# A change to a kernel

A Trainium2 kernel in raw Bass. Each change is traced through the code before it is run; then its result is given, and at the end why.

## The inputs

From the reference program:

~~~python
kernel_name = 'mk_seq_preln_d1_jaxref_r8_a8cc95'
~~~

The reference program's inputs, by name, type and shape:

~~~text
L0_attn_x: float32 [1, 2048, 256]
L0_attn_w_qkv: float32 [384, 256]
L0_attn_w_proj: float32 [256, 256]
L0_attn_q_gain: float32 [16]
L0_ffn_w_router: float32 [256, 8]
L0_ffn_w1: float32 [8, 256, 176]
L0_ffn_w2: float32 [8, 176, 256]
L0_ffn_w3: float32 [8, 256, 176]
L0_ffn_ws1: float32 [256, 352]
L0_ffn_ws2: float32 [352, 256]
L0_ffn_ws3: float32 [256, 352]
~~~

## The kernel

This version passes the check below. Parts that the changes do not touch are left out, as marked.

~~~python
from contextlib import ExitStack
import numpy as np
import concourse.bass as bass
from concourse import mybir
ALU = mybir.AluOpType
ACT = mybir.ActivationFunctionType
AX = mybir.AxisListType.X
F32 = mybir.dt.float32
F32R = mybir.dt.float32r
BF16 = mybir.dt.bfloat16
I32 = mybir.dt.int32
P = 128
T = 2048
D = 256
KD = D // P
NT = T // P
CH = 512
TPC = CH // P
NC = T // CH
NH, NKV, HD = 16, 4, 16
HPG = NH // NKV
QKV = (NH + 2 * NKV) * HD
# ... lines 23 to 26 left out
GROUP = 128
E, F, FS = 8, 176, 352
FH = F // 2
UP = 2 * F
SH = -(-FS // P)
FLAT = NC * SH
# ... lines 33 to 40 stand in the diff
LN_EPS = 1e-05
SCALE = HD ** -0.5
SMALL_STEPS = 11
EXP_LOW, EXP_HIGH = -80.0, 70.0
NPB = 4
NSB = 3
LAG = 2
UNITS = [(j, kt) for j in range(NC) for kt in range(TPC * (j + 1))]
NU = len(UNITS)
LAST_OF = [max(u for u, (c, _) in enumerate(UNITS) if c == j) for j in range(NC)]
# ... lines 51 to 53 left out
Q_PARTS, K_PARTS = (HI, LO, HI), (HI, HI, LO)
MOVES = 2 * len(Q_PARTS) + len(K_PARTS)
K_BY_ACT = 2
PIECES = [("shared", k) for k in range(KD)] + [("shared down",)]
# ... lines 58 to 69 stand in the diff
LAST_GROUP = {
    1: [("out", 1, 3)], 4: [("out", 0, 0)], 5: [("step", 0, 0)], 6: [("step", 1, 0)], 8: [("step", 2, 0)],
    9: [("step", 3, 0)], 12: [("out", 0, 1)], 14: [("step", 4, 0)], 15: [("step", 5, 0)], 16: [("step", 0, 1)],
    17: [("step", 1, 1)], 18: [("step", 6, 0)], 19: [("step", 2, 1)], 20: [("step", 3, 1)], 22: [("step", 7, 0)],
    24: [("out", 0, 2)], 26: [("step", 4, 1)], 27: [("step", 5, 1)], 28: [("step", 0, 2)], 29: [("step", 1, 2)],
    30: [("step", 6, 1)], 31: [("step", 2, 2)], 32: [("step", 3, 2)], 34: [("step", 7, 1)], 39: [("step", 4, 2)],
}
STEPS = 8
AFTER = {
    (0, 0): [("out", 0, 3), ("step", 5, 2)], (1, 0): [("step", 0, 3), ("step", 1, 3), ("step", 6, 2)],
    (2, 0): [("step", 2, 3), ("step", 3, 3)], (4, 0): [("step", 4, 3), ("step", 5, 3)],
    (5, 0): [("step", 7, 2), ("step", 6, 3)], (6, 1): [("step", 7, 3)],
# ... lines 82 to 93 stand in the diff
def moved(g, c):
# ... lines 95 to 101 stand in the diff
    return P if m < SH - 1 else FS - (SH - 1) * P
def first_col(u):
    j, kt = UNITS[u]
    return max(0, kt - TPC * j) * P
# ... lines 106 to 108 left out
def build(nc, x, w_qkv, w_proj, q_gain, w_router, w1, w2, w3, ws1, ws2_in, ws3, rope_cos, rope_sin, out):
    x_t = x.rearrange("a (t p) d -> (a p) t d", p=P)
    out_t = out.rearrange("a (t p) d -> (a p) t d", p=P)
    with ExitStack() as ctx:
        def sb(name, shape, dt, where=ctx):
            return where.enter_context(nc.sbuf_tensor(name, shape, dt))
        def sem(name):
            return ctx.enter_context(nc.semaphore(name))
# ... lines 117 to 122 left out
        levels = sb("levels", [P, NT], F32)
        numbers = sb("numbers", [P, TILES], F32)
        bases = sb("bases", [P, E], F32)
# ... lines 126 to 128 left out
        stats = sb("stats", [P, NT, 6], F32)
        y_scale = sb("y_scale", [P, NT], F32)
        sc = sb("sc", [P, 4, TPC, E], F32)
        sel_b = sb("sel_b", [P, TPC + 1, E], BF16)
        choice = sb("choice", [P, 2, TPC, E], F32)
        picked = sb("picked", [P, 2, TPC, E], F32)
        cw = sb("cw", [P, 3, TPC], F32)
# ... lines 136 to 141 stand in the diff
        tile_r = sb("tile_r", [P, TILES], I32)
        mv = sb("mv", [P, NT, 2], F32)
        sm = sb("sm", [P, 5, NT * HS], F32)
        x_aff = sb("x_aff", [P, 2, NT], F32)
        y_sb = sb("y_sb", [P, NT, D], F32)
        v_sb = sb("v_sb", [P, NT, VW], F32)
# ... lines 148 to 151 left out
        qk = sb("qk", [P, 2, PAIRS + 1, T], F32R, attn)
# ... lines 153 to 159 left out
        xs_3 = sb("xs_3", [P, 2, TPC, ROW], F32, tail)
# ... lines 161 to 166 left out
        sb("hold_xs_3", [P, 2 * TPC * ROW - 8 * P * KD], F32, last)
# ... lines 168 to 170 left out
        xs_0 = sb("xs_0", [P, 2, TPC, ROW], F32, last)
        cmp_ = sb("cmp_", [P, 2, TPC, E, E], F32, last)
        xs_1 = sb("xs_1", [P, 2, TPC, ROW], F32, last)
        last.close()
        moe = ExitStack()
        xg = sb("xg", [P, NXG, ROW], F32, moe)
# ... lines 177 to 182 left out
        sb("hold_parity", [P, (PAIRS + 1) * T], F32)
        prep = ExitStack()
        qkv = sb("qkv", [P, NT, QKV], F32, prep)
        over = ExitStack()
        x_sb = sb("x_sb", [P, NT, D], F32, over)
        over.close()
        qT = sb("qT", [P, 2, T], F32R, prep)
        wk_a = sb("wk_a", [P, NT, HS, HD], F32, prep)
        wk_b = sb("wk_b", [P, NT, HS + 1, HD], F32, prep)
        wk_c = sb("wk_c", [P, NT, HS, HD], F32, prep)
        split = ExitStack()
# ... lines 194 to 206 stand in the diff
        shift = sb("shift", [P, NH], F32, prep)
        small_w = sb("small_w", [P, 3, NH], F32, prep)
        shift_rows = sb("shift_rows", [P, NH, HD], F32, prep)
# ... lines 210 to 216 stand in the diff
        yfin = sb("yfin", [P, NC, 2, TPC, D], F32, over_w13)
        over_w13.close()
        w13 = sb("w13", [P, 2, KD, E, UP], F32R)
        ws = sb("ws", [P, 2, KD, 2, FS], F32R)
# ... lines 221 to 231 left out
        ld_raw = [sem(f"ld_raw{i}") for i in range(NRAW)]
        split_done = sem("split_done")
        split_step = sem("split_step")
        st_parts = [sem(f"st_parts{i}") for i in range(NSPLIT)]
# ... lines 236 to 240 left out
        consts = sem("consts")
# ... lines 242 to 267 left out
        s_ready = sem("s_ready")
# ... lines 269 to 280 left out
        zeroed = sem("zeroed")
        copied_pool = sem("copied_pool")
        copied_act = sem("copied_act")
        padded = sem("padded")
# ... lines 285 to 287 left out
        sil_ready = sem("sil_ready")
        hid_ready = sem("hid_ready")
        hid_hi_ready = sem("hid_hi_ready")
        hid_lo_pool = sem("hid_lo_pool")
# ... lines 292 to 297 stand in the diff
        xt_psum = sem("xt_psum")
        xt_hi_ready = sem("xt_hi_ready")
        xt_lo_ready = sem("xt_lo_ready")
        up_psum = sem("up_psum")
# ... lines 302 to 306 left out
        y_psum = sem("y_psum")
        yl_ready = sem("yl_ready")
        yo_ready = sem("yo_ready")
        landed = [sem(f"landed{i}") for i in range(NYO)]
# ... lines 311 to 321 stand in the diff
            for n, part in enumerate(Q_PARTS):
                if part == want:
                    queue.dma_start(qk_f[n:P:4, (g + 1) % 2, hf, cs],
                                    qT_f[2 * HD * hf:2 * HD * (hf + 1), part, cs]).then_inc(done, 16)
# ... lines 326 to 330 left out
        def step_use(n, j):
            return X_LAST + ORDER.index(("step", n, j)) + 1
# ... lines 333 to 337 left out
        def weight_parts(n, size):
            wb = (part1[:], wb_proj[:])[n]
# ... lines 340 to 342 left out
        def pieces_of(n):
            kind, *at = PIECES[n]
            if kind == "shared":
# ... lines 346 to 349 left out
            if kind == "shared down":
                return [(shared_rows(m), m * D, (D,), ws2_in[m * P:m * P + shared_rows(m), :],
                         [ws2_d[0:shared_rows(m), part, m, :] for part in range(2)]) for m in range(SH)]
            if kind == "up":
# ... lines 354 to 365 left out
        def raw_loaded(n):
            return 16 * sum(len(pieces_of(m)) for m in range(n % NRAW, n + 1, NRAW))
        def parts_stored(n):
            return 16 * 2 * sum(len(pieces_of(m)) for m in range(n % NSPLIT, n + 1, NSPLIT))
# ... lines 370 to 375 left out
        def _(sp):
# ... lines 377 to 385 left out
            def move_shifts(g):
                for hf in range(2):
                    half, row = divmod((2 * g + hf) * 2 * HD, P)
                    sp.dma_start(qk_f[3:P:4, (g + 1) % 2, hf, :].rearrange("p (a c) -> p a c", c=P),
                                 shT_f[row:row + 2 * HD, half, :].unsqueeze(1).broadcast_to([2 * HD, T // P, P])
                                 ).then_inc(ld_qk[0], 16)
            def move(g, c):
                if g == 0 and c == 0:
                    move_shifts(g)
                for want, ready, at in ((HI, hi_taken, NC * g + c + 1), (LO, x_free, round_use(g, c))):
                    sp.wait_ge(ready, at)
                    for hf in range(2):
                        move_q(sp, g, c, hf, want, ld_qk[c])
                    if g > 0 or c >= K_BY_ACT:
# ... lines 400 to 409 stand in the diff
                for r, at, shape, src, _ in pieces_of(n):
                    sp.dma_start(shaped(raw[0:r, n % NRAW, at:at + size_of(shape)], shape), src
                                 ).then_inc(ld_raw[n % NRAW], 16)
            def store_parts(n):
                sp.wait_ge(split_done, n + 1)
                for r, at, shape, _, to in pieces_of(n):
# ... lines 416 to 463 stand in the diff
            for c in range(NC):
                sp.wait_ge(ld_qk[c], moved(NKV - 1, c))
            sp.dma_start(ws[:].bitcast(F32), ws_d).then_inc(ld_ws, 16)
# ... lines 467 to 472 left out
                sp.dma_start(w13[:, part].bitcast(F32), w13_d[:, part]).then_inc(ld_w13, 16)
            for j in range(2, NC):
                sp.wait_ge(x_free, step_use(3, j - 1))
                sp.dma_start(res[:], x_t[:, j * TPC:(j + 1) * TPC, :]).then_inc(ld_res, 16)
# ... lines 477 to 482 stand in the diff
                row = nc.sync.value_load(tile_r[0:1, i:i + 1], min_val=0, max_val=ROWS - P)
                if i >= NXG:
                    last_use = i - NXG
                    sp.wait_ge(landed[last_use % NYO], 16 * (last_use // NYO + 1))
                sp.dma_start(xg[:, i % NXG, :], rows_d[bass.ds(row, P), :]).then_inc(ld_xg[i % NXG], 16)
            for b in range(NYO):
                sp.wait_ge(landed[b], 16 * len(range(b, TILES, NYO)))
            for c in range(NC):
                for w in range(2):
                    sp.dma_start(yfin[:, c, w], pair_d[w * T + c * CH:w * T + (c + 1) * CH, :].rearrange(
# ... lines 493 to 498 left out
        def _(pool):
            nc.gpsimd.memset(ident[:], 0.0).then_inc(consts, 1)
            nc.gpsimd.memset(ident_b[:], 0.0).then_inc(consts, 1)
            for t in (below, upto, before_b, ones_b):
                nc.gpsimd.memset(t[:], 1.0).then_inc(consts, 1)
            for t in (v_sb, sel_b, pads, shift_rows):
                nc.gpsimd.memset(t[:], 0.0).then_inc(consts, 1)
            pool.wait_ge(consts, 10)
            nc.gpsimd.memset(v_sb[:, :, HD:HD + 1], 1.0).then_inc(consts, 1)
            for t in (ident, ident_b):
                nc.gpsimd.affine_select(out=t[:], in_=t[:], compare_op=ALU.not_equal, fill=1.0, base=0,
                                        pattern=[[-1, P]], channel_multiplier=1).then_inc(consts, 1)
            for t, keep in ((below, ALU.is_gt), (upto, ALU.is_ge)):
                nc.gpsimd.affine_select(out=t[:], in_=t[:], compare_op=keep, fill=0.0, base=0,
                                        pattern=[[1, E], [-1, E]], channel_multiplier=0).then_inc(consts, 1)
# ... lines 514 to 521 stand in the diff
                pool.wait_ge(consts, numbered + 3)
                numbered += 2
            assert numbered == CONSTS - 2
            nc.gpsimd.tensor_copy(reach[:], bases[:]).then_inc(consts, 1)
# ... lines 526 to 533 left out
            small(G.tensor_scalar(bound, gain[:], float(HD), 0.0, ALU.mult, ALU.max))
            small(G.tensor_scalar(minus, gain[:], -float(HD), 0.0, ALU.mult, ALU.max))
            small(G.tensor_tensor(bound, bound, minus, ALU.add))
            small(G.tensor_scalar(over, bound, -2.0, (EXP_HIGH - EXP_LOW) / SCALE, ALU.mult, ALU.add))
            small(G.tensor_scalar(over, over, 0.0, -1.0, ALU.max, ALU.mult))
            small(G.tensor_scalar(over, over, EXP_HIGH / SCALE, 0.0, ALU.add, ALU.max))
# ... lines 540 to 544 left out
            assert steps["n"] == SMALL_STEPS
# ... lines 546 to 548 left out
            for c in range(1, NC):
                for t in range(TPC * c, TPC * (c + 1)):
                    ins = nc.gpsimd.tensor_scalar(x_sb[:, t, :], x_sb[:, t, :], x_aff[:, 0, t:t + 1],
                                                  x_aff[:, 1, t:t + 1], ALU.mult, ALU.add)
                ins.then_inc(xn_ready, 1)
            def mask(g, u):
                pool.wait_ge(exp_done, NSB + 2 * NU * g + 2 * (u + 1))
# ... lines 556 to 558 left out
                nc.gpsimd.affine_select(out=t, in_=t, compare_op=ALU.is_ge, fill=0.0, base=0,
                                        pattern=[[0, HPG], [1, P]], channel_multiplier=-1).then_inc(mask_done, 1)
            def split_piece(n):
                pool.wait_ge(ld_raw[n % NRAW], raw_loaded(n))
                if n >= NSPLIT:
                    pool.wait_ge(st_parts[n % NSPLIT], parts_stored(n - NSPLIT))
                for r, at, shape, _, _ in pieces_of(n):
                    a, hi, lo = (t[0:r, at:at + size_of(shape)] for t in (
                        raw[:, n % NRAW], parts[:, n % NSPLIT, 0], parts[:, n % NSPLIT, 1]))
                    nc.gpsimd.tensor_copy(hi, a).then_inc(split_step, 1)
                    taken["n"] += 1
                    pool.wait_ge(split_step, taken["n"])
                    ins = nc.gpsimd.tensor_tensor(lo, a, hi.bitcast(F32), ALU.subtract)
                ins.then_inc(split_done, 1)
            taken = {"n": 0}
            n = 0
            for g in range(NKV - 1):
# ... lines 576 to 585 stand in the diff
                    pool.wait_ge(sent[0], 16 * 2 * TPC)
                if j == 0:
                    pool.wait_ge(x_full, step_use(0, 0))
                nc.gpsimd.iota(xs_of[j][:, :, :, ID].bitcast(I32), pattern=[[T, 2], [P, TPC]], base=j * CH,
                               channel_multiplier=1).then_inc(ids_ready, 1)
            def second_copy(j):
                pool.wait_ge(x2_ready, j + 1)
# ... lines 593 to 599 stand in the diff
                    else:
                        pool.wait_ge(copied_act, j - 1)
                    pool.wait_ge(slots_ready, j + 1)
                for t in range(2 * part, 2 * part + 2):
                    for w in range(2):
                        nc.gpsimd.indirect_dma_start(
                            out=rows_d, out_offset=bass.IndirectOffsetOnAxis(ap=slots[:, j % 2, w, t:t + 1], axis=0),
                            in_=xs_of[j][:, w, t, :], in_offset=None).then_inc(sent[j], 16)
            for u in range(NU):
# ... lines 609 to 636 left out
            for i in range(TILES):
                pool.wait_ge(yo_ready, i + 1)
                nc.gpsimd.indirect_dma_start(
                    out=pair_d, out_offset=bass.IndirectOffsetOnAxis(ap=xg[:, i % NXG, ID:ID + 1].bitcast(I32), axis=0),
                    in_=yo[:, i % NYO, :], in_offset=None).then_inc(landed[i % NYO], 16)
        @block.scalar
        def _(act):
# ... lines 644 to 654 left out
            def take_qkv(c):
                for t in range(TPC * c, TPC * (c + 1)):
                    act.wait_ge(qkv_psum, t + 1)
                    nc.scalar.copy(qkv[:, t, :], ps[:, 4 + t % 3, 0:QKV]).then_inc(qkv_ready, 1)
# ... lines 659 to 668 left out
            magnitude_and_sign(0, QKV * D // P)
# ... lines 670 to 672 left out
            nc.scalar.copy(wqT[:].rearrange("p k c -> p (k c)"), xb[:, 0:KD * QKV]).then_inc(wT_ready, 1)
# ... lines 674 to 683 left out
            def exps(g, u):
                c0 = first_col(u)
                for hf in range(2):
                    n = 2 * u + hf
                    act.wait_ge(s_ready, 2 * NU * g + n + 1)
                    if hf == 0:
                        act.wait_ge(pv_done, NU * g + u + 1)
# ... lines 691 to 738 left out
            act.wait_ge(pv_done, NPB + NU * NKV)
# ... lines 740 to 781 left out
        def _(dve):
            chain = {"n": 0, "base": 0}
            def link(ins):
                chain["n"] += 1
                ins.then_inc(vseq, 1)
                dve.wait_ge(vseq, chain["base"] + chain["n"])
# ... lines 788 to 804 left out
            def round_weights(n, rows):
                dve.wait_ge(ld_w[n], 16)
                wb, _, _ = weight_parts(n, rows * D)
                V.tensor_copy(wb, wload[:, n, 0:rows, :].rearrange("p r d -> p (r d)")).then_inc(wb_ready, 1)
            def group_scales(n, rows):
                gr, size = rows * D // GROUP, rows * D
                _, mag, _ = weight_parts(n, size)
# ... lines 812 to 819 left out
            def ternary(n, rows):
# ... lines 821 to 835 left out
                V.tensor_tensor(wt, wb, diff, ALU.add).then_inc(tern_ready, 1)
# ... lines 837 to 857 left out
            round_weights(0, QKV // P)
            affine_x(0, 1)
            group_scales(0, QKV // P)
            ternary(0, QKV // P)
# ... lines 862 to 865 left out
            def columns_qk(g, t0, t1):
                q = qkv[:, t0:t1, bass.ds(g * HPG * HD, HPG * HD)].rearrange("p t (h d) -> p t h d", d=HD)
                return q, qkv[:, t0:t1, bass.ds(g * HD + NH * HD, HD)]
            def squares_qk(g, t0, t1):
# ... lines 870 to 872 left out
                V.tensor_tensor(a[:, :, 0:HPG, :], q, q, ALU.mult)
                link(V.tensor_tensor(a[:, :, HPG, :], k, k, ALU.mult))
                link(V.tensor_reduce(sm[:, 4, 0:nt * HS], a.rearrange("p t h d -> p (t h) d"), AX, ALU.add))
            def scale_qk(g, t0, t1):
                nt, n = t1 - t0, (t1 - t0) * HS
                q, k = columns_qk(g, t0, t1)
                b = wk_b[:, t0:t1]
                rs = rsqrt(n, sm[:, 4, 0:n], 1.0 / HD, RMS_EPS).rearrange("p (t h) -> p t h", h=HS)
                gq = gain[:, bass.ds(g * HPG, HPG)].unsqueeze(1).broadcast_to([P, nt, HPG])
                link(V.tensor_tensor(rs[:, :, 0:HPG], rs[:, :, 0:HPG], gq, ALU.mult))
                V.tensor_tensor(b[:, :, 0:HPG, :], q, rs[:, :, 0:HPG].unsqueeze(3).broadcast_to([P, nt, HPG, HD]),
                                ALU.mult)
                link(V.tensor_tensor(b[:, :, HPG, :], k, rs[:, :, HPG:HS].broadcast_to([P, nt, HD]), ALU.mult))
            def norm_qk(g, t0, t1):
                squares_qk(g, t0, t1)
                scale_qk(g, t0, t1)
            def rotate(t0, t1):
                nt = t1 - t0
                a, b, c = wk_a[:, t0:t1], wk_b[:, t0:t1], wk_c[:, t0:t1]
                flat = lambda ap: ap.rearrange("p t h d -> p t (h d)")
                cos = cos_sb[:, t0:t1].unsqueeze(2).broadcast_to([P, nt, HS, HD])
                V.tensor_tensor(a, b[:, :, 0:HS], cos, ALU.mult)
                for to, frm in ((0, half), (half, 0)):
                    sin = sin_sb[:, t0:t1, to:to + half].unsqueeze(2).broadcast_to([P, nt, HS, half])
                    ins = V.tensor_tensor(c[:, :, :, to:to + half], b[:, :, 0:HS, frm:frm + half], sin, ALU.mult)
                link(ins)
                V.tensor_tensor(flat(b[:, :, 0:HPG]), flat(a[:, :, 0:HPG]), flat(c[:, :, 0:HPG]), ALU.add)
                twice = lambda ap: ap[:, :, HPG, :].unsqueeze(2).broadcast_to([P, nt, 2, HD])
                link(V.tensor_tensor(b[:, :, HPG:, :], twice(a), twice(c), ALU.add))
                dve.sem_inc(rot_ready, 1)
            xuse = {"base": 0, "n": 0}
            def next_use():
                xuse["n"] += 1
                dve.wait_ge(x_full, xuse["base"] + xuse["n"])
            def take_round(g, c):
                next_use()
                if not (isinstance(g, int) and g == 0):
                    dve.wait_ge(ld_qk[c], moved(g - 1, c))
                    if c < K_BY_ACT:
                        dve.wait_ge(ld_first_k[c], 16 * len(K_PARTS))
                hi, lo = (qT[0:QKD, part, c * CH:(c + 1) * CH] for part in range(2))
                link(V.tensor_copy(hi, ps[0:QKD, X_BANK, :]))
                dve.sem_inc(hi_taken, 1)
                V.tensor_tensor(lo, ps[0:QKD, X_BANK, :], hi.bitcast(F32), ALU.subtract).then_inc(x_free, 1)
            def values(g):
                dve.wait_ge(pv_done, NPB + NU * g)
                V.tensor_copy(v_sb[:, :, 0:HD], qkv[:, :, bass.ds(g * HD + (NH + NKV) * HD, HD)]
                              ).then_inc(v_ready, 1)
            def copy_output(g, j):
                dve.wait_ge(pv_done, NPB + NU * g + LAST_OF[j] + 1)
                V.tensor_copy(o_sb[:], ps[:, O_BANK, :]).then_inc(o_copied, 1)
            def take_output(g, j):
                next_use()
                o = ps[:, X_BANK, :].rearrange("p (t h d) -> p t h d", t=TPC, h=HPG)
                link(V.reciprocal(rec[:], o[:, :, :, HD]))
                for t in range(TPC):
                    ins = V.tensor_tensor(
                        y_sb[:, TPC * j + t, bass.ds(g * HPG * HD, HPG * HD)].rearrange("p (h d) -> p h d", d=HD),
                        o[:, t, :, 0:HD], rec[:, t, :].unsqueeze(2).broadcast_to([P, HPG, HD]), ALU.mult)
                ins.then_inc(x_free, 1)
            def output(g, j):
                copy_output(g, j)
                take_output(g, j)
            dve.wait_ge(consts, CONSTS)
# ... lines 937 to 941 left out
            rotate(0, TPC)
            low_part_x(1)
            take_round(0, 0)
            low_part_x(2)
            round_weights(1, D // P)
            dve.wait_ge(qkv_ready, 2 * TPC)
# ... lines 948 to 967 stand in the diff
            group_scales(1, D // P)
            ternary(1, D // P)
            for c in range(NC):
                take_round(1, c)
            copy_output(0, NC - 1)
# ... lines 973 to 975 left out
            assert xuse["n"] == X_MID, xuse
            PER_GROUP = 26
            with dve.Fori(1, NKV - 1) as g:
                looped(g - 1, PER_GROUP)
                xuse["base"], xuse["n"] = X_MID + (g - 1) * uses(MID_GROUP), 0
                take_output(g - 1, NC - 1)
                output(g, 0)
                norm_qk(g + 1, 0, NT)
                output(g, 1)
                rotate(0, NT)
                output(g, 2)
                for c in range(NC):
                    take_round(g + 1, c)
                copy_output(g, NC - 1)
                values(g + 1)
                assert xuse["n"] == uses(MID_GROUP)
                loop_ends(NKV - 2, PER_GROUP)
            xuse["base"], xuse["n"] = X_LAST, 0
# ... lines 994 to 1005 left out
            def rms_scale(j):
                ms = sm[:, 4, 0:TPC]
                link(V.tensor_tensor(ms, mv[:, RMS, 0], mv[:, RMS, 0], ALU.mult))
                link(V.tensor_tensor(ms, ms, mv[:, RMS, 1], ALU.add))
                link(V.tensor_copy(y_scale[:, TPC * j:TPC * (j + 1)], rsqrt(TPC, ms, 1.0, RMS_EPS)))
            def next_bank():
                next_use()
                return bank_of(xuse["base"] + xuse["n"])
# ... lines 1014 to 1022 left out
            def add_residual(n, j):
# ... lines 1024 to 1027 left out
                for t in range(t0, t0 + 2):
                    ins = V.scalar_tensor_tensor(rows_of(j)[:, t, :], ps[:, bank, (t - t0) * D:(t - t0 + 1) * D],
                                                 y_scale[:, TPC * j + t:TPC * j + t + 1], res[:, t, :], ALU.mult, ALU.add)
# ... lines 1031 to 1035 left out
            def scale_x2(j):
# ... lines 1037 to 1039 left out
                for t in range(TPC):
                    ins = V.tensor_scalar(xs_of[j][:, 0, t, 0:D], rows_of(j)[:, t, :], mv[:, t, 0:1], sm[:, 3, t:t + 1],
                                          ALU.subtract, ALU.mult)
                ins.then_inc(x2_ready, 1)
            def logits(j):
                bank = next_bank()
                lg = ps[:, bank, 0:TPC * 2 * E].rearrange("p (t c e) -> p t e c", t=TPC, c=2)
                link(V.tensor_reduce(sc[:, 0], lg, AX, ALU.add))
                dve.sem_inc(x_free, 1)
                dve.sem_inc(logit_ready, 1)
            def choose(j):
                dve.wait_ge(score_ready, j + 1)
                s, rank = sc[:, 2], sc[:, 3]
                link(V.tensor_single_scalar(s, sc[:, 1], 1.0, ALU.add))
                link(V.reciprocal(s, s))
                mine = s.unsqueeze(3).broadcast_to([P, TPC, E, E])
                other = s.unsqueeze(2).broadcast_to([P, TPC, E, E])
                V.tensor_tensor(cmp_[:, 0], other, mine, ALU.is_gt)
                link(V.tensor_tensor(cmp_[:, 1], other, mine, ALU.is_equal))
                link(V.tensor_tensor(cmp_[:, 1], cmp_[:, 1], below[:].unsqueeze(1).broadcast_to([P, TPC, E, E]),
                                     ALU.mult))
                link(V.tensor_tensor(cmp_[:, 0], cmp_[:, 0], cmp_[:, 1], ALU.add))
                link(V.tensor_reduce(rank, cmp_[:, 0], AX, ALU.add))
# ... lines 1063 to 1065 left out
                link(V.tensor_tensor(picked[:], choice[:], s.unsqueeze(1).broadcast_to([P, 2, TPC, E]), ALU.mult))
                link(V.tensor_reduce(cw[:, 0:2], picked[:], AX, ALU.add))
                link(V.tensor_tensor(cw[:, 2], cw[:, 0], cw[:, 1], ALU.add))
                link(V.reciprocal(cw[:, 2], cw[:, 2]))
                link(V.tensor_tensor(xs_of[j][:, :, :, WEIGHT], cw[:, 0:2], cw[:, 2].unsqueeze(1).broadcast_to([P, 2, TPC]),
                                     ALU.mult))
            def place(j):
# ... lines 1073 to 1075 left out
                link(V.tensor_tensor(at, got[:, 0:TPC], reach[:].unsqueeze(1).broadcast_to([P, TPC, E]), ALU.add))
                link(V.tensor_tensor(picked[:], choice[:], at.unsqueeze(1).broadcast_to([P, 2, TPC, E]), ALU.mult))
                if j >= 2:
                    dve.wait_ge(sent[j - 2], 16 * 2 * TPC)
                link(V.tensor_reduce(cw[:, 0:2], picked[:], AX, ALU.add))
                V.tensor_copy(slots[:, j % 2], cw[:, 0:2]).then_inc(slots_ready, 1)
                link(V.tensor_tensor(reach[:], reach[:], got[:, TPC], ALU.add))
                dve.sem_inc(x_free, 1)
            def list_tiles():
# ... lines 1085 to 1096 stand in the diff
                link(V.tensor_tensor(past, numbers[:].unsqueeze(2).broadcast_to([P, TILES, E]),
                                     count.unsqueeze(1).broadcast_to([P, TILES, E]), ALU.is_ge))
                link(V.tensor_reduce(te[:, 0], past, AX, ALU.add))
                V.tensor_single_scalar(tile_e[:], te[:, 0], float(E - 1), ALU.min).then_inc(experts_ready, 1)
                link(V.tensor_tensor(past, past, back.unsqueeze(1).broadcast_to([P, TILES, E]), ALU.mult))
                link(V.tensor_reduce(te[:, 1], past, AX, ALU.add))
                link(V.scalar_tensor_tensor(te[:, 1], numbers[:], float(P), te[:, 1], ALU.mult, ALU.add))
                V.tensor_copy(tile_r[:], te[:, 1]).then_inc(rows_ready, 1)
            def hidden(n):
# ... lines 1106 to 1111 left out
                V.tensor_tensor(hid[0:r, n % 2, :], sil[0:r, n % 2, :], ps[0:r, 2 + n % 2, :], ALU.mult
# ... lines 1113 to 1119 left out
            def take_shared(j):
                dve.wait_ge(down_done, SH * (j + 1))
                V.tensor_tensor(rows_of(j).rearrange("p t d -> p (t d)"), ps[:, 4:6, :].rearrange("p b c -> p (b c)"),
                                rows_of(j).rearrange("p t d -> p (t d)"), ALU.add).then_inc(evicted, 1)
            g = NKV - 1
            take_output(g - 1, NC - 1)
            output(g, 0)
# ... lines 1127 to 1133 left out
            output(g, 1)
# ... lines 1135 to 1146 left out
            copy_output(g, 2)
            row_stats(1, LN)
            take_output(g, 2)
# ... lines 1150 to 1164 left out
            copy_output(g, 3)
            take_output(g, 3)
# ... lines 1167 to 1210 left out
            def tile_hidden(i):
                dve.wait_ge(sil2_ready, i + 1)
                V.scalar_tensor_tensor(hid2[:, i % 2, :], sil2[:, i % 2, :], xg[:, i % NXG, WEIGHT:WEIGHT + 1],
                                       ps[:, i % 2, F:UP], ALU.mult, ALU.mult).then_inc(hid2_ready, 1)
# ... lines 1215 to 1219 left out
            def tile_out(i):
# ... lines 1221 to 1223 left out
                V.tensor_tensor(yo[:, i % NYO, :], ps[:, 4 + i % 2, 0:D], yl[:, i % 2, :], ALU.add).then_inc(yo_ready, 1)
# ... lines 1225 to 1253 left out
        def _(pe):
# ... lines 1255 to 1258 left out
            pe.wait_ge(consts, CONSTS)
# ... lines 1260 to 1292 left out
            def next_use():
                pe.wait_ge(x_free, xuse["base"] + xuse["n"])
                xuse["n"] += 1
            def turn_round(c, parts):
                pe.wait_ge(rot_ready, parts)
                if isinstance(xuse["base"], int) and xuse["base"] + xuse["n"] == 0:
                    pe.wait_ge(shift_ready, 1)
                    xuse["n"] += 1
                else:
                    next_use()
                for t in range(TPC):
                    ins = nc.tensor.transpose(ps[0:QKD, X_BANK, t * P:(t + 1) * P],
                                              wk_b[:, TPC * c + t, :, :].rearrange("p h d -> p (h d)"), ident[:])
                ins.then_inc(x_full, 1)
            turn_x(0)
            turn_ternary(0, QKV // P).then_inc(ternT, 1)
# ... lines 1309 to 1322 left out
            pe.wait_ge(qkv_ready, NT)
            def scores(g, u, par):
                j, kt = UNITS[u]
                c0 = first_col(u)
                for hf in range(2):
                    n = 2 * u + hf
                    prev = n - NSB if n >= NSB else [q - 2 * NU for q in range(2 * NU) if q % NSB == n][-1]
                    pe.wait_ge(exp_done, NSB + 2 * NU * g + prev + 1)
                    if hf == 0 and kt == 0:
                        pe.wait_ge(ld_qk[j], moved(g, j))
                        if g == 0 and j < K_BY_ACT:
                            pe.wait_ge(ld_first_k[j], 16 * len(K_PARTS))
                    for h in range(2):
                        rows = slice(SLOT * h, SLOT * (h + 1))
                        ins = M(ps[:, 2 * (n % NSB) + h, c0:CH], qk[rows, par, PAIRS, kt * P:(kt + 1) * P],
                                qk[rows, par, hf, j * CH + c0:(j + 1) * CH], start=True, stop=True,
                                tile_position=(SLOT * h, 0))
                    ins.then_inc(s_ready, 1)
            diagonal = [u for u in range(NU) if on_diagonal(u)]
            def times_values(g, u):
# ... lines 1343 to 1350 left out
                else:
                    pe.wait_ge(exp_done, NSB + 2 * NU * g + 2 * (u + 1))
# ... lines 1353 to 1367 left out
            def step(n, j):
# ... lines 1369 to 1371 left out
                assert use == xuse["base"] + xuse["n"]
# ... lines 1373 to 1377 left out
                elif n in (2, 3):
# ... lines 1379 to 1389 left out
                elif n in (4, 5):
                    pe.wait_ge(x2_ready, j + 1)
                    turn_half(bank, xs_of[j][:, 0, :, 0:D], n - 4)
                elif n == 6:
# ... lines 1394 to 1403 left out
                else:
# ... lines 1405 to 1407 left out
                    for t in range(TPC):
                        n_after = TPC - t
                        ins = M(ps[:, bank, (t + 1) * E:(TPC + 1) * E].rearrange("p (t e) -> p t e", e=E), ones_b[:],
                                sel_b[:, t, :].unsqueeze(1).broadcast_to([P, n_after, E]), start=False,
                                stop=(t == TPC - 1), skip_group_check=True)
                    ins.then_inc(x_full, 1)
            def exchange(g, schedule, q, parts_next):
                for kind, *args in schedule.get(q, ()):
                    if kind == "out":
                        turn_output(g - args[0], args[1])
                    elif kind == "round" and args[0] == 1:
                        turn_round(args[1], parts_next)
                    elif kind == "round":
                        turn_round(args[1], 1 + args[1])
                    elif kind == "weights":
                        pe.wait_ge(tern_ready, 2)
                        next_use()
                        turn_ternary(1, D // P).then_inc(x_full, 1)
                    else:
                        step(*args)
# ... lines 1428 to 1441 stand in the diff
                xuse["base"], xuse["n"] = X_MID + (g - 1) * uses(MID_GROUP), 0
                attend(g, MID_GROUP, True, NC + 1 + g)
                assert xuse["n"] == uses(MID_GROUP)
            xuse["base"], xuse["n"] = X_LAST, 0
            attend(NKV - 1, LAST_GROUP, False)
            assert xuse["n"] == uses(LAST_GROUP)
            def up(n):
# ... lines 1449 to 1453 left out
                if n == FLAT - 1:
                    pe.wait_ge(hid2_ready, TILES)
                    pe.wait_ge(ht_lo_ready, TILES)
# ... lines 1457 to 1466 left out
            def down(n):
                j, m = divmod(n, SH)
                r = shared_rows(m)
                if n == FLAT_FIRST:
                    pe.wait_ge(yo_ready, TILES)
                elif m == 0 and j > 0:
# ... lines 1473 to 1485 left out
            def after(key):
                for kind, *args in AFTER.get(key, ()):
                    if kind == "out":
                        turn_output(NKV - 1, args[1])
                    else:
                        step(*args)
            pe.wait_ge(exp_done, NSB + 2 * NU * NKV)
# ... lines 1493 to 1499 left out
            assert xuse["n"] == len(ORDER)
# ... lines 1501 to 1506 left out
            def tile_up(i, e):
                pe.wait_ge(xt_lo_ready, i + 1)
                n = 0
                for a, w in ((xt_hi, w13_hi), (xt_hi, w13_lo), (xt_lo, w13_hi)):
                    for k in range(KD):
                        ins = M(ps[:, i % 2, 0:UP], a[:, i % 2, k, :],
                                w[:, k, bass.ds(e, 1), :].rearrange("p e f -> p (e f)"), start=(n == 0),
# ... lines 1514 to 1522 left out
            def tile_down(i, e):
# ... lines 1524 to 1527 left out
                for h in range(2):
                    M(ps[:, 4 + i % 2, :], ht_hi[0:FH, i % 2, h, :],
                      w2_parts[0:FH, h, bass.ds(e, 1), :, :].rearrange("p e c d -> p (e c d)"), start=(h == 0),
                      stop=False, skip_group_check=True)
                for h in range(2):
                    ins = M(ps[:, 4 + i % 2, 0:D], ht_lo[0:FH, i % 2, h, :],
                            w2_parts[0:FH, h, bass.ds(e, 1), 0, :].rearrange("p e d -> p (e d)"), start=False,
# ... lines 1535 to 1587 left out
~~~

## The check

Each version is built for the chip and then run in the instruction-level simulator with its race detector on. The run must end, and the outputs must be finite and agree with the reference within bounds. A version can fail by a data race, a semaphore race, a deadlock, NaN or inf, wrong values, a read of memory that it has not written, or a refusal by the build. The simulator fills memory that was never written with NaN and refuses most reads of bytes that still belong to an earlier tile.

## Change 1, to the kernel above

~~~diff
--- before.py
+++ after.py
@@ -33,8 +33,9 @@
 TILES = (2 * T - E) // P + E
 NYO = 4
 SPARE = TILES - 2 * T // P
-ROWS = E * T + SPARE * P
-PADS = 15
+SEG = T + P
+ROWS = E * SEG + SPARE * P
+PADS = E + SPARE
 ID, WEIGHT = D, D + 1
 ROW = D + 2
 RMS_EPS = 1.1920929e-07
@@ -58,12 +59,12 @@
 PIECES += [("up", w, k, half) for w in range(2) for k in range(KD) for half in range(2)]
 PIECES += [("down", h, pair) for h in range(2) for pair in range(E // 2)]
 PIECE_COLS = 3 * D
-NRAW, NSPLIT = 3, 2
+NRAW, NSPLIT = 3, 3
 CONSTS = 24
 NXG = 8
 NEXT_ROUNDS = {26 + 2 * r: [("round", 1, r)] for r in range(ROUNDS)}
 FIRST_GROUP = {
-    0: [("round", 0, 1)], 4: [("out", 0, 0)], 8: [("round", 0, 2)], 12: [("out", 0, 1)], 16: [("round", 0, 3)],
+    7: [("round", 0, 2)], 8: [("out", 0, 0)], 12: [("out", 0, 1)], 14: [("round", 0, 3)],
     24: [("out", 0, 2)], **{30 + 2 * r: [("round", 1, r)] for r in range(ROUNDS)}, NU - 1: [("weights",)],
 }
 MID_GROUP = {1: [("out", 1, 3)], 4: [("out", 0, 0)], 12: [("out", 0, 1)], 24: [("out", 0, 2)], **NEXT_ROUNDS}
@@ -82,12 +83,12 @@
 }
 def uses(schedule):
     return sum(len(v) for v in schedule.values())
-X_FIRST = 1
+X_FIRST = 2
 X_MID = X_FIRST + uses(FIRST_GROUP)
 X_LAST = X_MID + (NKV - 2) * uses(MID_GROUP)
 def round_use(g, c):
-    if g == 0 and c == 0:
-        return 1
+    if g == 0 and c < X_FIRST:
+        return c + 1
     schedule, base = (FIRST_GROUP, X_FIRST) if g < 2 else (MID_GROUP, X_MID + (g - 2) * uses(MID_GROUP))
     before = [v for u in sorted(schedule) for v in schedule[u]]
     return base + before.index(("round", min(g, 1), c)) + 1
@@ -95,7 +96,7 @@
     return 16 * (MOVES + (2 if c == 0 else 0)) * (g + 1) - (16 * len(K_PARTS) if c < K_BY_ACT else 0)
 ORDER = [v for u in sorted(LAST_GROUP) for v in LAST_GROUP[u]] + [v for u in sorted(AFTER) for v in AFTER[u]]
 EXP_AT = {19: 0, 31: 1}
-SPLIT_AT = {3: 1, 11: 3, 23: 6}
+SPLIT_AT = {(1, 3): 2, (1, 11): 4, (1, 23): 3, (2, 3): 2, (2, 11): 5, (2, 23): 3}
 FLAT_FIRST = (NC - 1) * SH
 LOW_ON_DVE = range(4, FLAT)
 def shared_rows(m):
@@ -136,6 +137,7 @@
         ints = sb("ints", [P, TILES], I32)
         slots = sb("slots", [P, 2, 2, TPC], I32)
         reach = sb("reach", [P, E], F32)
+        ends = sb("ends", [P, E], I32)
         tl = sb("tl", [P, 3, E], F32)
         te = sb("te", [P, 2, TILES], F32)
         tile_e = sb("tile_e", [P, TILES], I32)
@@ -194,13 +196,13 @@
         raw = sb("raw", [P, NRAW, PIECE_COLS], F32, split)
         parts = sb("parts", [P, NSPLIT, 2, PIECE_COLS], F32R, split)
         split.close()
-        part1 = sb("part1", [P, QKV * D // P], BF16, prep)
-        part2 = sb("part2", [P, QKV * D // P + QKV * D // P // GROUP], BF16, prep)
         xT_hi = sb("xT_hi", [P, 2, KD, CH], F32R, prep)
         xT_lo = sb("xT_lo", [P, 2, KD, CH], F32R, prep)
         tern = sb("tern", [P, 2, 3, D], BF16, prep)
         wload = sb("wload", [P, 2, 3, D], F32, prep)
         wb_proj = sb("wb_proj", [P, 2 * D], BF16, prep)
+        part1 = sb("part1", [P, QKV * D // P], BF16, prep)
+        part2 = sb("part2", [P, QKV * D // P + QKV * D // P // GROUP], BF16, prep)
         cos_sb = sb("cos_sb", [P, NT, HD], F32, prep)
         sin_sb = sb("sin_sb", [P, NT, HD], F32, prep)
         gain = sb("gain", [P, NH], F32, prep)
@@ -210,7 +212,7 @@
         shT = sb("shT", [P, 2, P], F32R, prep)
         wqT = sb("wqT", [P, KD, QKV], F32R, prep)
         pads = sb("pads", [P, 1, ROW], F32, prep)
-        pad_ids = sb("pad_ids", [P, ROWS // P, 1], I32, prep)
+        pad_ids = sb("pad_ids", [P, PADS, 1], I32, prep)
         prep.close()
         x2T = sb("x2T", [P, NC, 2, KD, CH], F32R)
         over_w13 = ExitStack()
@@ -292,6 +294,7 @@
         hid_lo_dve = sem("hid_lo_dve")
         down_done = sem("down_done")
         evicted = sem("evicted")
+        ends_ready = sem("ends_ready")
         rows_ready = sem("rows_ready")
         experts_ready = sem("experts_ready")
         ld_xg = [sem(f"ld_xg{i}") for i in range(NXG)]
@@ -311,11 +314,12 @@
         ld_fin = [sem(f"ld_fin{c}") for c in range(NC)]
         fin_ready = sem("fin_ready")
         rows_d = nc.dram_tensor("rows_by_expert", (ROWS, ROW), F32, kind="Internal").ap()
+        pads_d = nc.dram_tensor("pad_rows", (PADS * P, ROW), F32, kind="Internal").ap()
         w13_d = nc.dram_tensor("w13_parts", (P, 2, KD, E, UP), F32, kind="Internal").ap()
         ws_d = nc.dram_tensor("ws_parts", (P, 2, KD, 2, FS), F32, kind="Internal").ap()
         ws2_d = nc.dram_tensor("ws2_parts", (P, 2, SH, D), F32, kind="Internal").ap()
         w2_d = nc.dram_tensor("w2_parts_d", (FH, 2, E, 2, D), F32, kind="Internal").ap()
-        pair_d = nc.dram_tensor("pair_out", (2 * T + ROWS, D), F32, kind="Internal").ap()
+        pair_d = nc.dram_tensor("pair_out", (2 * T + PADS * P, D), F32, kind="Internal").ap()
         qk_f, qT_f, shT_f = (t[:].bitcast(F32) for t in (qk, qT, shT))
         def move_q(queue, g, c, hf, want, done):
             cs = slice(c * CH, (c + 1) * CH)
@@ -400,10 +404,6 @@
                         move_k(sp, g, c, want, ld_qk[c])
                 if g > 0 and c == 0:
                     move_shifts(g)
-            def clear_rows(b0, b1):
-                for b in range(b0, b1):
-                    sp.dma_start(rows_d[b * PADS * P:(b + 1) * PADS * P, :].rearrange("(k p) c -> p k c", p=P),
-                                 pads[:].broadcast_to([P, PADS, ROW])).then_inc(zeroed, 16)
             def load_raw(n):
                 if n >= NRAW:
                     sp.wait_ge(split_done, n - NRAW + 1)
@@ -416,48 +416,37 @@
                     for part in range(2):
                         sp.dma_start(to[part], shaped(parts_f[0:r, n % NSPLIT, part, at:at + size_of(shape)], shape)
                                      ).then_inc(st_parts[n % NSPLIT], 16)
-            def next_piece(n):
-                if n + NRAW - 1 < len(PIECES):
-                    load_raw(n + NRAW - 1)
-                store_parts(n)
-            def number_pads(b):
-                sp.dma_start(rows_d[b * PADS * P:(b + 1) * PADS * P, ID:ID + 1].rearrange("(k p) c -> p k c", p=P),
-                             pad_ids[:, b * PADS:(b + 1) * PADS, :].bitcast(F32),
-                             allow_slow_non_contiguous=True).then_inc(padded, 16)
+            def next_pieces(n0, n1):
+                for n in range(n0, n1):
+                    store_parts(n)
+                    if n + NRAW < len(PIECES):
+                        load_raw(n + NRAW)
             parts_f = parts[:].bitcast(F32)
-            blocks = ROWS // (PADS * P)
-            assert len(PIECES) == 10 + blocks
             sp.wait_ge(ones_ready, 2)
             sp.wait_ge(shift_ready, 1)
             for c in range(NC):
                 move(0, c)
+            for n in range(NRAW):
+                load_raw(n)
             sp.wait_ge(consts, CONSTS)
-            clear_rows(0, 4)
+            sp.dma_start(pads_d.rearrange("(k p) c -> p k c", p=P), pads[:].broadcast_to([P, PADS, ROW])).then_inc(zeroed, 16)
             for c in range(NC):
                 move(1, c)
-            clear_rows(4, 7)
-            sp.wait_ge(s_ready, 2 * NU + 2 * (LAG + 1))
-            for n in range(NRAW - 1):
-                load_raw(n)
-            clear_rows(7, blocks)
-            for n in range(4):
-                next_piece(n)
+            sp.wait_ge(zeroed, 16)
+            sp.dma_start(pads_d[:, ID:ID + 1].rearrange("(k p) c -> p k c", p=P), pad_ids[:].bitcast(F32),
+                         allow_slow_non_contiguous=True).then_inc(padded, 16)
+            next_pieces(0, 6)
             for c in range(NC):
                 move(2, c)
-                if c < NC - 1:
-                    next_piece(4 + 2 * c)
-                    next_piece(5 + 2 * c)
-            sp.wait_ge(zeroed, 16 * blocks)
-            for n in range(10, 14):
-                next_piece(n)
-                number_pads(n - 10)
+            next_pieces(6, 9)
+            sp.wait_ge(padded, 16)
+            sp.dma_start(rows_d[E * SEG:ROWS, :], pads_d[E * P:PADS * P, :]).then_inc(padded, 16)
+            next_pieces(9, 16)
             for c in range(NC):
                 move(3, c)
-                for n in range(14 + 2 * c, min(16 + 2 * c, len(PIECES))):
-                    next_piece(n)
-                    number_pads(n - 10)
+            next_pieces(16, len(PIECES))
             for b in range(NSPLIT):
-                sp.wait_ge(st_parts[b], parts_stored(len(range(b, len(PIECES), NSPLIT)) * NSPLIT - NSPLIT + b))
+                sp.wait_ge(st_parts[b], parts_stored(max(range(b, len(PIECES), NSPLIT))))
             sp.wait_ge(s_ready, 2 * NU * (NKV - 1))
             sp.dma_start(res[:], x_t[:, 0:TPC, :]).then_inc(ld_res, 16)
             sp.wait_ge(x_free, X_LAST)
@@ -477,6 +466,7 @@
             sp.wait_ge(pv_done, NPB + NU * NKV)
             sp.dma_start(w2_parts[0:FH].bitcast(F32), w2_d).then_inc(ld_w2, 16)
             sp.wait_ge(rows_ready, 1)
+            sp.wait_ge(padded, 16 * (2 + E))
             for j in range(NC):
                 sp.wait_ge(sent[j], 16 * 2 * TPC)
             for i in range(TILES):
@@ -514,8 +504,8 @@
             nc.gpsimd.affine_select(out=before_b[:], in_=before_b[:], compare_op=ALU.is_gt, fill=0.0, base=0,
                                     pattern=[[1, P]], channel_multiplier=-1).then_inc(consts, 1)
             numbered = 16
-            nc.gpsimd.iota(pad_ids[:, :, 0], pattern=[[P, ROWS // P]], base=2 * T, channel_multiplier=1).then_inc(consts, 1)
-            for to, n, step in ((levels[:], NT, P), (numbers[:], TILES, 1), (bases[:], E, T)):
+            nc.gpsimd.iota(pad_ids[:, :, 0], pattern=[[P, PADS]], base=2 * T, channel_multiplier=1).then_inc(consts, 1)
+            for to, n, step in ((levels[:], NT, P), (numbers[:], TILES, 1), (bases[:], E, SEG)):
                 nc.gpsimd.iota(ints[:, 0:n], pattern=[[step, n]], base=0, channel_multiplier=0).then_inc(consts, 1)
                 pool.wait_ge(consts, numbered + 2)
                 nc.gpsimd.tensor_copy(to, ints[:, 0:n]).then_inc(consts, 1)
@@ -576,10 +566,9 @@
                 for u in range(NU):
                     if on_diagonal(u):
                         mask(g, u)
-                    for _ in range(SPLIT_AT.get(u, 0) if g > 0 else 0):
-                        if n < len(PIECES):
-                            split_piece(n)
-                            n += 1
+                    for _ in range(SPLIT_AT.get((g, u), 0)):
+                        split_piece(n)
+                        n += 1
             assert n == len(PIECES)
             def number_rows(j):
                 if j == 2:
@@ -593,7 +582,6 @@
                 nc.gpsimd.tensor_copy(xs_of[j][:, 1, :, 0:D], xs_of[j][:, 0, :, 0:D]).then_inc(copied_pool, 1)
             def send_rows(j, part):
                 if part == 0:
-                    pool.wait_ge(padded, 16 * (ROWS // (PADS * P)))
                     pool.wait_ge(ids_ready, j + 1)
                     if j < 2:
                         pool.wait_ge(copied_pool, j + 1)
@@ -948,20 +936,19 @@
             squares_qk(0, TPC, 2 * TPC)
             low_part_x(3)
             scale_qk(0, TPC, 2 * TPC)
+            rotate(TPC, 2 * TPC)
             dve.wait_ge(qkv_ready, NT)
             values(0)
-            rotate(TPC, 2 * TPC)
+            take_round(0, 1)
             squares_qk(0, 2 * TPC, NT)
-            for c in range(1, NC):
-                take_round(0, c)
-                if c == 1:
-                    copy_output(0, 0)
-                    scale_qk(0, 2 * TPC, NT)
-                    take_output(0, 0)
-                if c == 2:
-                    output(0, 1)
-                if c < NC - 1:
-                    rotate(TPC * (c + 1), TPC * (c + 2))
+            copy_output(0, 0)
+            scale_qk(0, 2 * TPC, NT)
+            rotate(2 * TPC, 3 * TPC)
+            take_round(0, 2)
+            take_output(0, 0)
+            rotate(3 * TPC, NT)
+            output(0, 1)
+            take_round(0, 3)
             norm_qk(1, 0, NT)
             output(0, NC - 2)
             rotate(0, NT)
@@ -1085,12 +1072,13 @@
                 count, tiles, back = tl[:, 0], tl[:, 1], tl[:, 2]
                 wide = cmp_[:].rearrange("p a t e f -> p (a t e f)")
                 over = wide[:, 0:E * NT].rearrange("p (e k) -> p e k", k=NT)
+                V.tensor_copy(ends[:], reach[:]).then_inc(ends_ready, 1)
                 link(V.tensor_tensor(count, reach[:], bases[:], ALU.subtract))
                 link(V.tensor_tensor(over, count.unsqueeze(2).broadcast_to([P, E, NT]),
                                      levels[:].unsqueeze(1).broadcast_to([P, E, NT]), ALU.is_gt))
                 link(V.tensor_reduce(tiles, over, AX, ALU.add))
                 prefix = wide[:, 0:E * E].rearrange("p (e f) -> p e f", f=E)
-                V.tensor_scalar(back, tiles, -float(P), float(T), ALU.mult, ALU.add)
+                V.tensor_scalar(back, tiles, -float(P), float(SEG), ALU.mult, ALU.add)
                 link(V.tensor_tensor(prefix, upto[:], tiles.unsqueeze(1).broadcast_to([P, E, E]), ALU.mult))
                 link(V.tensor_reduce(count, prefix, AX, ALU.add))
                 past = wide[:, 0:TILES * E].rearrange("p (i e) -> p i e", e=E)
@@ -1428,14 +1416,20 @@
             def attend(g, schedule, following, parts_next=None):
                 for q in range(NU):
                     u = q + LAG
-                    if u < NU:
+                    if isinstance(g, int) and g == 0 and TPC <= u < TPC + LAG:
+                        pass
+                    elif u < NU:
                         scores(g, u, (g + 1) % 2)
                     elif following:
                         scores(g + 1, u - NU, g % 2)
                     times_values(g, q)
                     exchange(g, schedule, q, parts_next)
+                    if isinstance(g, int) and g == 0 and q == TPC - 1:
+                        for u in range(TPC, TPC + LAG):
+                            scores(g, u, 1)
             for u in range(LAG):
                 scores(0, u, 1)
+            turn_round(1, 2)
             attend(0, FIRST_GROUP, True, NC + 1)
             assert xuse["n"] == X_MID
             for g in range(1, NKV - 1):
~~~

### Trace

**1. The diff in order.**
- Constants: SEG 2176, ROWS 18304, PADS 15.
- NSPLIT goes 2 to 3, FIRST_GROUP and X_FIRST change, and `round_use` follows. SPLIT_AT is keyed by (group, unit).
- SBUF: `ends` [P, 8] I32 is new, `part1`/`part2` move behind `wb_proj`, and `pad_ids` shrinks to 15 columns.
- Semaphore `ends_ready` and DRAM `pads_d` are new, and `pair_d` is resized.
- SP queue: `clear_rows`/`number_pads` go. `pads_d` is filled, numbered and copied once to the spare rows, and pieces are reordered.
- SP, before the xg loads: `sp.wait_ge(padded, 16 * (2 + E))`.
- Pool: iota sizes, SPLIT_AT use, and the `padded` wait dropped from `send_rows`.
- DVE: order of group 0, the `ends` copy, and `back` with SEG.
- PE: `turn_round(1, 2)` before group 0, with scores of units 4 and 5 deferred.

**2. Numbers.** TILES = 4088//128 + 8 = 39 and SPARE = 39 - 32 = 7. ROWS = 8*2176 + 7*128 = 18304 and PADS = 15. PIECES = 3 + 8 + 8 = 19. SPLIT_AT sums 2+4+3+2+5+3 = 19, so `assert n == len(PIECES)` holds. FIRST_GROUP has 5 + 4 + 1 = 10 uses, so X_MID = 12, as before (1 + 11). The value limit `max_val=ROWS - P` follows ROWS. `pad_ids` runs from 4096 to 4096 + 1919, and `pair_d` has 4096 + 1920 rows, so the ids stay in bounds.

**3. Does the split overlay reach live data?** raw is 3*768*4 = 9216 B and parts is 3*2*768*4 = 18432 B, together 27648. Over them lie xT_hi 8192, xT_lo 8192, tern 3072, wload 6144 and wb_proj 1024, which is 26624, then 1024 B of `part1`. The raw loads are issued after `move(0, 3)`, which waits on x_free of round (0,3). DVE takes that round after `dve.wait_ge(qkv_ready, NT)`, so the projection has read xT by then. parts is first written by Pool at (1, 3), after `mask(1, 3)` waits for that unit's exponentials. PE issues those scores after `("weights",)` at q = 39 of group 0, which reads `tern`. `part1` belongs to weight 0 by `(part1[:], wb_proj[:])[n]`. The overlay holds on the printed lines.

**4. X bank order in group 0.** PE takes round 0, round 1 (before attend), round 2 at q=7, out 0 at q=8, out 1 at q=12, round 3 at q=14, out 2 at q=24, rounds 1.x at 30 to 36, and weights at 39. DVE takes rounds 0 and 1, round 2, `take_output(0, 0)`, `output(0, 1)`, round 3, output 2, and the rest. The orders agree. `turn_round(1, 2)` needs rot_ready 2, and `rotate(TPC, 2 * TPC)` supplies it before `take_round(0, 1)`. Round 2 needs 3, from `rotate(2 * TPC, 3 * TPC)` ahead of `take_round(0, 2)`. Round 3 needs 4, from `rotate(3 * TPC, NT)`.

**5. Can the deferred scores block?** Units 4 and 5 would be scored at q=2 and 3. They are skipped there and issued after q=3, then q=4 scores unit 6, so the s_ready order stays 4, 5, 6. `scores(0, 4)` waits for ld_qk[1], which depends on round 1 only. `copy_output(0, 0)` waits for pv_done of unit 3, which PE issues before this. No cycle shows. The act queue's first K moves are in left-out lines; their use number for c=1 is now 2, earlier than the old one.

**6. SP against Pool on the pieces.** SP issues load_raw 0..2 after move(0), then move(1), then next_pieces(0, 6). Pool splits 0 and 1 at (1,3), and 2..5 at (1,11). Split 3 waits for store 0 and for load 3, which SP issues after store 0. Pieces 6..8 at (1,23) need loads issued with stores 3..5, and those precede move(2). The middle trip holds. Pieces 9 and 10 at (2,3) need loads from next_pieces(6, 9), after move(2), whose rounds are at q=26..32 of group 1. Pieces 11..15 are at (2,11), and 16..18 at (2,23) are loaded with n=13..15. No cycle.

**7. Pad chain on SP.** `pads_d` is filled with zeroed +16. After `sp.wait_ge(zeroed, 16)` the id column is written with padded +16. After `sp.wait_ge(padded, 16)`, the copy `rows_d[E * SEG:ROWS, :]` of 896 rows from `pads_d[E * P:PADS * P]`, also 896 rows, gives padded +16. The Trainium skill ("DMA: Bandwidth & Descriptors") says a dependent DMA needs the earlier one's full completion count, and both waits give it. The total on `padded` is 32.

**8. Who supplies the other E increments?** SP later runs `sp.wait_ge(padded, 16 * (2 + E))`, which is 160. Eight more DMAs of 16 are required: the 128 pad rows behind each expert's last real row, at offsets from `ends`. `ends` is written by `V.tensor_copy(ends[:], reach[:]).then_inc(ends_ready, 1)`. Does any line wait on `ends_ready` or read `ends`? No printed line does.

**9. Could such a line hide in the omitted parts?** The omitted lines are untouched, and `ends` and `ends_ready` are new names in this diff. Hunk offsets confirm that nothing is missing. After the `send_rows` hunk (593 to 582, one line fewer) the offset is -12, and the next hunk is 948 to 936, also -12. Lines 609 to 636, where Pool would send them, are therefore unchanged. Could an old left-out line raise `padded`? The old total was nine `number_pads` calls, n = 10 to 18, and the old wait was 16 * 135/15 = 144, so those nine alone met it. Nothing old supplies 128 more.

**10. What follows.** `padded` stops at 32 and SP stays at the wait for 160, before the loop that loads `xg`. ld_xg is never raised, so no expert tile is formed and Pool's `pool.wait_ge(yo_ready, i + 1)` never passes for i = 0. The run cannot end. Even without that wait, the tail rows of each expert's last tile in `rows_d` would be unwritten, but the loads are never issued.

**11. Remaining places.** `back` = SEG - P*tiles matches `bases` stepping by SEG. `ends` costs 32 B and `pad_ids` gives back 480 B. The fp32 to int32 copy has the form already used for `tile_r`. Dropping the wait in `send_rows` is harmless for the spare rows, because E * SEG lies above every real slot.

**12. Weighing.** No build fault or race showed in the re-ordered schedule before the SP wait. The unmet count is certain on every schedule: 32 arrives against 160. The forecast is a hang at `sp.wait_ge(padded, 16 * (2 + E))`.

Verdict before the run: it deadlocks (chance of passing: 3 in 100).

### Result

The version deadlocked.

~~~text
DeadlockException: Deadlock detected!
simulate(): machine quiescent with 37 timeline(s) still parked — deadlock:
  core 0 I-1480: parked on SemWait { wait: SyncWait { sync_type: semaphore, id: 203, ant_name: Some("yo_ready"), wait_mode: sem_ge_imm, wait_value: Some(1), wait_reg: None }, receive_overhead_ns: 8 }
  core 0 I-2662: parked on SemWait { wait: SyncWait { sync_type: semaphore, id: 192, ant_name: Some("xt_psum"), wait_mode: sem_ge_imm, wait_value: Some(1), wait_reg: None }, receive_overhead_ns: 8 }
  core 0 I-379: parked on SemWait { wait: SyncWait { sync_type: semaphore, id: 167, ant_name: Some("padded"), wait_mode: sem_ge_imm, wait_value: Some(160), wait_reg: None }, receive_overhead_ns: 0 }
[cut]
~~~

## Trying a fix

Step 8 found it: I-379 is parked on `padded` at `wait_value: Some(160)`, the SP wait for `16 * (2 + E)`. Only 32 can arrive, so `yo_ready` and `xt_psum` stay below 1. Eight pad copies at `ends` are missing; SP can issue them after `sent`.

~~~diff
--- before.py
+++ after.py
@@ -467,7 +467,11 @@
             sp.dma_start(w2_parts[0:FH].bitcast(F32), w2_d).then_inc(ld_w2, 16)
             sp.wait_ge(rows_ready, 1)
-            sp.wait_ge(padded, 16 * (2 + E))
             for j in range(NC):
                 sp.wait_ge(sent[j], 16 * 2 * TPC)
+            sp.wait_ge(ends_ready, 1)
+            for e in range(E):
+                end = nc.sync.value_load(ends[0:1, e:e + 1], min_val=0, max_val=E * SEG - P)
+                sp.dma_start(rows_d[bass.ds(end, P), :], pads_d[e * P:(e + 1) * P, :]).then_inc(padded, 16)
+            sp.wait_ge(padded, 16 * (2 + E))
             for i in range(TILES):
                 row = nc.sync.value_load(tile_r[0:1, i:i + 1], min_val=0, max_val=ROWS - P)
~~~

Eight copies raise `padded` from 32 to 160 before any `xg` load. Each writes 128 rows from `ends[e]`, at most `e * SEG + T`, so it stays inside its segment and covers the last tile's tail. The ids in `pads_d` landed before the earlier wait for 16. The risks are a dynamic destination, eight more loaded registers, and a fault past the old stop, such as a race or wrong values. They look small. Chance of passing: 82 in 100.

The patched version passed the check.

The run confirms the cure: SP issues the eight missing copies, `padded` reaches its count and the tail rows hold pad data. The patched version was not run on a chip. Waiting for `sent` first is more order than the copies need, since each block starts at the first row behind an expert's real rows.

## Why change 1 failed

The deciding rule is the code's own count: a wait passes only if the increments that can arrive before it add up to at least its value. Before the change `clear_rows` and `number_pads` covered all of `rows_d`, and nine numbering DMAs met Pool's old wait for 144. A chip would hang too (not run): the Trainium skill ("Debugging Trainium Hangs") lists unsatisfiable semaphore waits as a cause.

The trace in hindsight. The forecast of a hang was right. Steps 7 and 8 decided it, and step 9 secured it by the hunk offsets and the old total. Step 5 has one false clause: the use number for c = 1 is not earlier than the old one, since the old `round_use(0, 1)` was `X_FIRST` 1 + index 0 + 1 = 2 as well. Step 5 left the act queue's first K moves open, in left-out lines; the patched version leaves them alone and passed, so the simulator found no fault there. The same pass bears out, for the simulator, the overlay of step 3 and the piece schedule of step 6.

To carry over. When a change alters the increments of a semaphore or a wait on it, add up the increments that can arrive before each wait passes and see that they reach its value. Look also for a reader of each new buffer and a waiter on each new semaphore.
